# A change to a kernel

A Trainium2 kernel in raw Bass. Each change is traced through the code before it is run; then its result is given, and at the end why.

## The inputs

From the reference program:

~~~python
kernel_name = 'mk_decoder_preln_d1_seqx_r4_4fdc66'
~~~

The reference program's inputs, by name, type and shape:

~~~text
x: float32 [16, 256, 256]
ctx_1024: float32 [16, 77, 256]
L0_attn_W: float32 [256, 768]
L0_xattn_Wq: float32 [256, 256]
L0_xattn_bq: float32 [256]
L0_xattn_Wk: float32 [256, 256]
L0_xattn_bk: float32 [256]
L0_xattn_Wv: float32 [256, 256]
L0_xattn_bv: float32 [256]
L0_ffn_Wfc_s: float32 [256, 1024]
L0_ffn_bfc_s: float32 [1024]
L0_ffn_Wproj_s: float32 [1024, 256]
L0_ffn_bproj_s: float32 [256]
L0_ffn_Wr: float32 [256, 8]
L0_ffn_Wfc: float32 [8, 256, 1024]
L0_ffn_bfc: float32 [8, 1024]
L0_ffn_Wproj: float32 [8, 1024, 256]
L0_ffn_bproj: float32 [8, 256]
~~~

## The kernel

This version passes the check below. Parts that the changes do not touch are left out, as marked.

~~~python
from contextlib import ExitStack
import concourse.bass as bass
from concourse import mybir
F32 = mybir.dt.float32
F16 = mybir.dt.float16
I32 = mybir.dt.int32
U32 = mybir.dt.uint32
ALU = mybir.AluOpType
ACT = mybir.ActivationFunctionType
AX = mybir.AxisListType
ds = bass.ds
P = 128
LN_EPS = 1e-5
ATTN_EPS = 1e-6
W_SCALE = 256.0
A_SCALE = 16.0
UNSCALE = 1.0 / (W_SCALE * A_SCALE)
LAG = 4
def decoder_layer(nc, x, ctx_in, attn_w, wq_in, bq_in, wk_in, bk_in, wv_in, bv_in,
                  fc_s, bfc_s, proj_s, bproj_s, wr_in, fc, bfc, proj, bproj, out):
    B, S, D = x.shape
    CK = ctx_in.shape[1]
    E, _, H = fc.shape
    T = B * S
    TB = S // P
    TILES = T // P
    DK = D // P
    FC = H // P
    BLK = S
    NSH = T // BLK
    NRT = 2 * T // BLK + E - 1
    NBLK = NSH + NRT
    ROW = D + E + 1
    HALVES = 2 * (E + 1)
    SCALE = float(D) ** -0.5
    PADS = 3
    PAD_STEPS = NRT // PADS
    assert NRT % 4 == 3 and NRT % PADS == 0 and PAD_STEPS == B - 3
    assert S == 256 and D == 256 and H == 1024 and CK <= P
    rows_dram = nc.dram_tensor("rows_by_expert", [NRT * BLK, ROW], F32).ap()
    x2_dram = nc.dram_tensor("x2_residual", [T, D], F32).ap()
    def tiles_of(ap, b):
        return ap.rearrange("(b t p) n -> b p t n", t=TB, p=P)[ds(b, 1)].rearrange("b p t n -> p (b t) n")
    out_rows = out.rearrange("b s d -> (b s) d")
    x_rows = x.rearrange("b s d -> (b s) d")
    with ExitStack() as stack:
        def sb(name, shape, dt):
            return stack.enter_context(nc.sbuf_tensor(name, shape, dt))
        def pb(name, shape, dt=F32):
            return stack.enter_context(nc.psum_tensor(name, shape, dt))
        def sem(name):
            return stack.enter_context(nc.semaphore(name))
        w1 = sb("w1_parts", [P, HALVES * 2048], F16)
        w2 = sb("w2_parts", [P, HALVES * 2048], F16)
# ... lines 55 to 57 left out
        stage1 = sb("stage_w1", [P, 1024], F32)
        stage2 = sb("stage_w2", [P, 4, 256], F32)
# ... lines 60 to 80 left out
        max8 = sb("max8", [P, TB, 8], F32)
        max8_at = sb("max8_at", [P, TB, 8], U32)
        top = sb("top_values", [P, TILES, 2], F32)
        top_f = sb("top_experts", [P, TILES, 2], F32)
        dest = sb("dest_rows", [P, 2, TILES], I32)
        blk_expert = sb("block_expert", [P, NRT], I32)
        FW = ROW * TB + 512 + 1024 + 512 + 1024 + 512 + 256
        fbuf = sb("expert_buffers", [P, FW], F32)
        at = [0]
        def cut(n):
            at[0] += n
            return fbuf[:, at[0] - n:at[0]]
        xrow = cut(ROW * TB).rearrange("p (t w) -> p t w", t=TB)
        x2blk = cut(512).rearrange("p (t n) -> p t n", t=TB)
        xT = [cut(512).bitcast(F16).rearrange("p (k l n) -> p k l n", k=DK, l=2) for _ in range(2)]
        g32 = [cut(256) for _ in range(2)]
        gs = [cut(256).bitcast(F16).rearrange("p (l n) -> p l n", l=2) for _ in range(4)]
        ybuf = cut(512).rearrange("p (t n) -> p t n", t=TB)
        b2blk = cut(256)
        gate = [sb(f"gate{i}", [P, TB], F32) for i in range(2)]
        token = [sb(f"token{i}", [P, TB], I32) for i in range(2)]
        last = (HALVES - 6) * 2048
        tail1 = w1[:, last:last + 4 * 2048].bitcast(F32)
        tail2 = w2[:, last:last + 4 * 2048].bitcast(F32)
        regions = [[tail1, 0, 4096], [tail2, 0, 4096], [fbuf, 0, FW]]
        def lend(n, pattern=None, **dims):
            for r in regions:
                if r[2] - r[1] >= n:
                    r[1] += n
                    ap = r[0][:, r[1] - n:r[1]]
                    return ap.rearrange(pattern, **dims) if pattern else ap
            raise ValueError("no room")
# ... lines 113 to 135 left out
        flat_stage = [stage1[:, :], stage2[:, :, :].rearrange("p c n -> p (c n)")]
        route = [[tail2, 0, 4096]]
        def scratch(n):
            route[0][1] += n
            return tail2[:, route[0][1] - n:route[0][1]]
        TE = TILES * E
        def te(ap):
            return ap.rearrange("p (t e) -> p t e", e=E)
        hot = [te(scratch(TE)) for _ in range(2)]
# ... lines 145 to 188 left out
        ypair = [bank_kv, bank_st]
        rowT_ps = bank7[:, :].bitcast(F16)
        s = {}
        for name in ("proj_loaded proj_hi proj_lo const_loaded x_loaded ctx_loaded w1_loaded w2_loaded x2_stored pads_stored "
                     "ident16_set ones_set ident_set pow_set biasT_done bias_ready "
                     "sums_step stats_step var_ready rstd_ready xn1_ready xn2_ready xn3_ready "
                     "t1_done t2_done t3_done t1_copied t2_copied t1_split t2_split t3_copied "
                     "kv_done q_done expk_ready v_copied expq_ready reluk_ready reluq_ready kfeat_ready qfeat_ready "
                     "state_done state_copied attn_done z_step x1_ready "
                     "ctxT_done ctxT_copied k2v2_done k2_ready v2_ready q2_done q2_ready "
                     "scores_done smax_step smax_ready p_ready rinv_ready pT_done pT_copied pv_done x2_ready "
                     "logits_done logits_copied max_step top_step top_ready hi_step xf_ready w1_hi w2_hi w1_lo w2_lo "
                     "route_step route_iota last_w1_loaded last_w2_loaded last_hi last_lo exp_gate counts_done picked_ready routed rows_sent "
                     "up_done gelu_done g_hi g_ready down_done y_read y_ready rowT_done xT_ready "
                     "meta_taken carried xrow_loaded x2blk_loaded b2_loaded y_stored y_added").split():
            s[name] = sem(name)
        block = stack.enter_context(nc.Block())
        def live(b):
            return not isinstance(b, int) or 0 <= b < B
        def got(eng, name, b):
            eng.wait_ge(s[name], b + 1)
        def got_if(eng, name, b):
            if isinstance(b, int):
                b = min(b, B - 1)
                if b < 0:
                    return
            eng.wait_ge(s[name], b + 1)
        def apart(eng):
            eng.wait_ge(s["ones_set"], 1)
        def steps(eng, step, first, end):
            for i in range(-2, first):
                step(i)
            with eng.Fori(first, end) as i:
                step(i)
            for i in range(end, B + LAG + 1):
                step(i)
        def half_of(i):
            if isinstance(i, int) and not LAG <= i < B:
                return 2 * E + i if i in (0, 1) else None
            return i - LAG
        def part_count(i):
            if isinstance(i, int) and not LAG <= i < B:
                return min(max(i, 0), 2)
            return i - (LAG - 2)
        def stream(eng, body):
            body(0, 0, False, None)
            body(1, 1, False, "shared")
            with eng.Fori(1, NSH // 2 - 1) as j:
                for c in range(2):
                    body(2 * j + c, c, False, "shared")
            body(NSH - 2, 0, False, "shared")
            body(NSH - 1, 1, False, "shared")
            body(NSH, 0, True, "shared")
            body(NSH + 1, 1, True, "routed")
            with eng.Fori(0, (NRT - 3) // 4) as j:
                for c in range(4):
                    body(4 * j + (NSH + 2 + c), c % 2, True, "routed", at_start=c == 0)
            body(NBLK - 1, 0, True, "routed", at_start=True)
        def is_last(G):
            return isinstance(G, int) and G == NBLK - 1
        def next_kind(G, routed):
            if is_last(G):
                return None
            return "routed" if routed or (isinstance(G, int) and G == NSH - 1) else "shared"
        w1_half = fc.rearrange("e (k p) f -> (e k) p f", p=P)
        w2_half = proj.rearrange("e (h c p) n -> (e h) p c n", p=P, c=4)
        @block.sync
        def _(sp):
            def load(dst, src):
                sp.dma_start(dst, src).then_inc(s["const_loaded"], 16)
            sp.dma_start(rows[:, 0:TB, 0:D], tiles_of(x_rows, 0)).then_inc(s["x_loaded"], 16)
            for k in range(DK):
                rows_k = slice(k * P, (k + 1) * P)
                sp.dma_start(flat_stage[k][:, 0:3 * D], attn_w[rows_k, :]).then_inc(s["proj_loaded"], 16)
                sp.dma_start(flat_stage[k][:, 3 * D:4 * D], wq_in[rows_k, :]).then_inc(s["proj_loaded"], 16)
            load(wk, wk_in.rearrange("(k p) n -> p k n", p=P))
            load(wv, wv_in.rearrange("(k p) n -> p k n", p=P))
# ... lines 266 to 272 left out
            w2_shared = proj_s.rearrange("(h c p) n -> h p c n", p=P, c=4)
            def load_half(half, before):
                shared = isinstance(half, int) and half >= 2 * E
                a = w1_shared[half - 2 * E] if shared else w1_half[ds(half, 1)].rearrange("a p f -> p (a f)")
                c = w2_shared[half - 2 * E] if shared else w2_half[ds(half, 1)].rearrange("a p c n -> p (a c) n")
                sp.wait_ge(s["w1_lo"], before)
                sp.dma_start(stage1[:, :], a).then_inc(s["w1_loaded"], 16)
                sp.wait_ge(s["w2_lo"], before)
                sp.dma_start(stage2[:, :, :], c).then_inc(s["w2_loaded"], 16)
            def step(i):
                if isinstance(i, int) and i == 0:
# ... lines 284 to 293 left out
                if (isinstance(b, int) and 1 <= b < B) or not isinstance(b, int):
                    sp.wait_ge(s["x_loaded"], b * 16)
                    sp.dma_start(rows[:, ds(b * TB, TB), 0:D], tiles_of(x_rows, b)).then_inc(s["x_loaded"], 16)
                if live(i - 1):
                    b = i - 1
# ... lines 299 to 309 left out
            sp.wait_ge(s["logits_done"], B)
            sp.wait_ge(s["pads_stored"], PAD_STEPS * 16)
            def load_b2(G, e):
                sp.wait_ge(s["y_read"], G)
                src = bproj_s.rearrange("(a n) -> a n", a=1) if isinstance(e, int) else bproj[ds(e, 1)]
                sp.dma_start(b2blk, src.broadcast_to([P, D])).then_inc(s["b2_loaded"], 16)
            def finish_shared(G):
                got(sp, "y_ready", G)
                sp.dma_start(tiles_of(out_rows, G), ybuf).then_inc(s["y_stored"], 16)
            def shared_block(G):
                if isinstance(G, int) and G == 0:
                    sp.wait_ge(s["x2_stored"], B * 16)
                else:
                    sp.wait_ge(s["y_ready"], G)
                sp.dma_start(x2blk, tiles_of(x2_dram, G)).then_inc(s["x2blk_loaded"], 16)
                load_b2(G, E)
                if not (isinstance(G, int) and G == 0):
                    finish_shared(G - 1)
            for G in range(3):
                shared_block(G)
            sp.wait_ge(s["routed"], 1)
            load_half(2 * E - 4, HALVES - 4)
            with sp.Fori(1, NSH // 2 - 1) as j:
                for c in range(2):
                    shared_block(2 * j + (1 + c))
            sp.wait_ge(s["rows_sent"], 2 * TILES * 16)
            def load_rows(n):
                sp.wait_ge(s["meta_taken"], n)
                sp.dma_start(xrow, tiles_of(rows_dram, n)).then_inc(s["xrow_loaded"], 16)
            def expert_of(n):
                return sp.value_load(blk_expert[0:1, ds(n, 1)], min_val=0, max_val=E - 1)
            load_rows(0)
            shared_block(NSH - 1)
            load_rows(1)
            load_b2(NSH, expert_of(0))
            finish_shared(NSH - 1)
            with sp.Fori(1, NRT - 1) as n:
                load_rows(n + 1)
                load_b2(n + NSH, expert_of(n))
            load_b2(NRT - 1 + NSH, expert_of(NRT - 1))
        @block.gpsimd
        def _(pool):
# ... lines 352 to 356 left out
            pool.affine_select(out=ident[:, :], in_=ident[:, :], compare_op=ALU.not_equal, fill=1.0,
                               base=0, pattern=[[-1, P]], channel_multiplier=1).then_inc(s["ident_set"], 1)
            pool.memset(pad_row.bitcast(I32)[:, ROW - 1:ROW], T).then_inc(s["pow_set"], 1)
            pool.wait_ge(s["pow_set"], 3)
            pool.affine_select(out=earlier[:, :], in_=earlier[:, :], compare_op=ALU.is_gt, fill=0.0,
                               base=0, pattern=[[1, P]], channel_multiplier=-1).then_inc(s["ident_set"], 1)
            pool.wait_ge(s["ident_set"], 1)
            pool.tensor_copy(ident16[:, :], ident[:, :]).then_inc(s["ident16_set"], 1)
            def convert_lo(half, before):
                pool.wait_ge(s["w1_hi"], before + 1)
                pool.tensor_tensor(w1[:, ds(half * 2048 + 1024, 1024)], stage1[:, :], w1[:, ds(half * 2048, 1024)],
                                   ALU.subtract).then_inc(s["w1_lo"], 1)
            def step(i):
                if (half := half_of(i)) is not None:
                    convert_lo(half, part_count(i))
                if not isinstance(i, int) or i < B + LAG - 1:
                    pool.wait_ge(s["var_ready"], i + 3)
                    pool.tensor_tensor(rstd[:, :], var_eps[:, :], minus_half[:, :], ALU.pow)\
                        .then_inc(s["rstd_ready"], 1)
            steps(pool, step, LAG, B)
            pool.wait_ge(s["logits_done"], B)
            pool.wait_ge(s["xf_ready"], B)
            pool.iota(iota_i, [[0, TILES], [1, E]], base=0, channel_multiplier=0).then_inc(s["route_iota"], 1)
            pool.iota(iota_blk_i, [[1, NRT]], base=0, channel_multiplier=0).then_inc(s["route_iota"], 1)
            pool.memset(keep, 1.0).then_inc(s["route_iota"], 1)
            pool.memset(ones_e, 1.0)
            pool.wait_ge(s["route_iota"], 3)
            pool.memset(keep[:, :, 0:1], 0.0).then_inc(s["route_iota"], 1)
            pool.iota(rows_i[:, :, ROW - 1], [[P, TILES]], base=0, channel_multiplier=1)\
                .then_inc(s["route_iota"], 1)
            pool.wait_ge(s["route_iota"], 5)
            pool.wait_ge(s["routed"], 1)
            pool.wait_ge(s["pads_stored"], PAD_STEPS * 16)
            for t in range(TILES):
                for j in range(2):
                    pool.indirect_dma_start(
                        out=rows_dram, out_offset=bass.IndirectOffsetOnAxis(ap=dest[:, j, t:t + 1].bitcast(U32), axis=0),
                        in_=rows[:, t, :], in_offset=None).then_inc(s["rows_sent"], 16)
            staged = ((w1, stage1[:, :], w1_half, stage1[:, :], "w1_loaded"),
                      (w2, flat_stage[1], w2_half, stage2[:, :, :], "w2_loaded"))
            for q in range(4):
                half = 2 * E - 4 + q
                for k, (w, stage, weights, dst, loaded) in enumerate(staged):
                    hi = w[:, half * 2048:half * 2048 + 1024]
                    lo = w[:, half * 2048 + 1024:half * 2048 + 2048]
                    if q == 0:
                        pool.wait_ge(s[loaded], (HALVES - 3) * 16)
                    else:
                        pool.wait_ge(s["last_" + loaded], q * 16)
                    pool.tensor_scalar(stage, stage, W_SCALE, None, ALU.mult).then_inc(s["last_hi"], 1)
                    pool.wait_ge(s["last_hi"], 4 * q + 2 * k + 1)
                    pool.tensor_copy(hi, stage).then_inc(s["last_hi"], 1)
                    pool.wait_ge(s["last_hi"], 4 * q + 2 * k + 2)
                    pool.tensor_tensor(lo, stage, hi, ALU.subtract).then_inc(s["last_lo"], 1)
                    if q < 3:
                        pool.wait_ge(s["last_lo"], 2 * q + k + 1)
                        pool.dma_start(dst, weights[half + 1]).then_inc(s["last_" + loaded], 16)
            last_token = pool.to_reg(T - 1)
            def add_block(n, parity):
                pool.wait_ge(s["y_ready"], n + (NSH + 1))
                pool.wait_ge(s["carried"], n)
                if isinstance(n, int) and n == 0:
                    pool.wait_ge(s["y_stored"], NSH * 16)
                else:
                    pool.wait_ge(s["y_added"], n * (16 * TB))
                pool.tensor_tensor(carrier[:, :], minus_half[:, 0:1], minus_half[:, 0:1], ALU.add)\
                    .then_inc(s["carried"], 1)
                for t in range(TB):
                    pool.indirect_dma_start(
                        out=out_rows, out_offset=bass.IndirectOffsetOnAxis(ap=token[parity][:, t:t + 1].bitcast(U32), axis=0),
                        in_=ybuf[:, t, :], in_offset=None, bounds_check=last_token, oob_is_err=False,
                        compute_op=ALU.add).then_inc(s["y_added"], 16)
            add_block(0, 0)
            with pool.Fori(0, (NRT - 1) // 2) as j:
                for c in range(2):
                    add_block(2 * j + (1 + c), (1 + c) % 2)
            pool.wait_ge(s["y_added"], NRT * TB * 16)
        @block.scalar
        def _(act):
            def copy(dst, src, name):
                act.activation(dst, src, ACT.Copy).then_inc(s[name], 1)
            def convert_w1(half, before):
                act.wait_ge(s["w1_loaded"], (before + 1) * 16)
                act.activation(w1[:, ds(half * 2048, 1024)], stage1[:, :], ACT.Copy, scale=W_SCALE)
                act.activation(stage1[:, :], stage1[:, :], ACT.Copy, scale=W_SCALE).then_inc(s["w1_hi"], 1)
            def convert_w2(half, before):
                act.wait_ge(s["w2_loaded"], (before + 1) * 16)
                act.activation(w2[:, ds(half * 2048, 1024)], flat_stage[1], ACT.Copy, scale=W_SCALE)\
                    .then_inc(s["w2_hi"], 1)
            def step(i):
                if live(i):
                    got(act, "t1_done", i)
                    act.activation(xnT[0][:, :, 0, :], tr, ACT.Copy, scale=A_SCALE).then_inc(s["t1_copied"], 1)
                if live(i - 1):
                    got(act, "state_done", i - 1)
# ... lines 452 to 464 left out
                if live(i):
                    got(act, "kv_done", i)
                    got_if(act, "kfeat_ready", i - 1)
                    act.activation(expk, bank_kv[:, :, 0:D], ACT.Exp, scale=UNSCALE).then_inc(s["expk_ready"], 1)
                    got_if(act, "state_done", i - 1)
                    act.activation(kfeat, bank_kv[:, :, 0:D], ACT.Relu, scale=UNSCALE).then_inc(s["reluk_ready"], 1)
                    act.activation(vones[:, :, 0:D], bank_kv[:, :, D:2 * D], ACT.Copy, scale=UNSCALE)\
                        .then_inc(s["v_copied"], 1)
                    got(act, "q_done", i)
                    got_if(act, "qfeat_ready", i - 1)
                    act.activation(expq, qps, ACT.Exp, scale=UNSCALE).then_inc(s["expq_ready"], 1)
                if live(i - 3):
                    got(act, "pT_done", i - 3)
                    got_if(act, "pv_done", i - 4)
                    copy(probT[0:CK, :], pT_ps[0:CK, :], "pT_copied")
                if live(i - 2):
                    got(act, "t2_done", i - 2)
                    act.activation(xnT[1][:, :, 0, :], tr, ACT.Copy, scale=A_SCALE).then_inc(s["t2_copied"], 1)
                if live(i):
                    got_if(act, "attn_done", i - 1)
                    act.activation(qfeatT, qps, ACT.Relu, scale=UNSCALE).then_inc(s["reluq_ready"], 1)
                if live(i - 2):
                    got(act, "ctxT_done", i - 2)
# ... lines 488 to 509 left out
            for k in range(DK):
                op = act.activation(proj16[:, k, 0, :], flat_stage[k], ACT.Copy, scale=W_SCALE)
            op.then_inc(s["proj_hi"], 1)
            steps(act, step, LAG + 1, B)
            act.wait_ge(s["route_step"], 1)
            act.activation(edlog, dlog, ACT.Exp).then_inc(s["exp_gate"], 1)
            def body(G, parity, routed, before, at_start=False):
                e = E
                if routed:
                    e = act.value_load(blk_expert[0:1, ds(G - NSH, 1)], min_val=0, max_val=E - 1)
                for f in range(FC):
                    got(act, "up_done", FC * G + f)
                    if not (isinstance(G, int) and FC * G + f < 2):
                        act.wait_ge(s["g_ready"], FC * G + (f - 1))
                    bias = bias_cols[:, ds(e * FC + f, 1)]
                    act.activation(g32[f % 2], hid[f % 2][:, 0:BLK], ACT.Gelu_apprx_tanh, bias=bias,
                                   scale=UNSCALE).then_inc(s["gelu_done"], 1)
                    if f == 5 and not is_last(G):
                        got(act, "rowT_done", G + 1)
                        copy(xT[1 - parity].rearrange("p k l n -> p (k l n)"), rowT_ps, "xT_ready")
            act.wait_ge(s["logits_done"], B)
            stream(act, body)
        @block.vector
        def _(dve):
            route_count = [0]
            def chain(op, name, count, own=False):
                op.then_inc(s[name], 1)
                if own:
                    apart(dve)
                dve.wait_ge(s[name], count)
            def layer_norm(n, b):
                got_if(dve, f"t{n + 1}_done", b - 1)
                if n == 2:
                    got_if(dve, "xf_ready", b - 1)
                for t in range(TB):
                    r = rows[:, ds(b * TB + t, 1), 0:D].rearrange("p a n -> p (a n)")
                    op = dve.tensor_scalar(xn[n][:, t, :], r, mv[:, n, t, 0:1],
                                           rstd[:, n * TB + t:n * TB + t + 1], ALU.subtract, ALU.mult)
                op.then_inc(s[f"xn{n + 1}_ready"], 1)
            def split_lo(n):
                dve.scalar_tensor_tensor(xnT[n][:, :, 1, :], tr, A_SCALE, xnT[n][:, :, 0, :], ALU.mult, ALU.subtract)\
                    .then_inc(s[f"t{n + 1}_split"], 1)
            def step(i):
# ... lines 553 to 569 left out
                if live(i - 3):
# ... lines 571 to 573 left out
                    chain(dve.reduce_max(nmax[:, :], sc_ps, AX.X, negate=True), "smax_step", b + 1)
                    dve.tensor_scalar(nbias[:, :], nmax[:, :], SCALE, None, ALU.mult).then_inc(s["smax_ready"], 1)
                if live(i - 4):
                    b = i - 4
# ... lines 578 to 657 left out
            def then(op):
                route_count[0] += 1
                chain(op, "route_step", route_count[0])
            def over_e(ap):
                return ap.rearrange("p (t a) -> p t a", a=1).broadcast_to([P, TILES, E])
# ... lines 663 to 672 left out
            def route(part):
                if part == 0:
                    dve.wait_ge(s["exp_gate"], 1)
                    then(dve.tensor_scalar(gden, edlog, 1.0, None, ALU.add))
                    then(dve.reciprocal(g1, gden))
                elif part == 1:
                    then(dve.tensor_tensor(g2, g1, edlog, ALU.mult))
                    dve.tensor_tensor(gated, hot[0], over_e(g1), ALU.mult)
                elif part == 2:
                    then(dve.tensor_tensor(chosen, hot[1], over_e(g2), ALU.mult))
                    then(dve.tensor_tensor(rows[:, :, D:D + E], gated, chosen, ALU.add))
                elif part == 3:
                    dve.wait_ge(s["counts_done"], 1)
                    then(dve.tensor_copy(totals, count_ps[:, 1, :].rearrange("p (t e) -> p e t", e=E)))
                elif part == 4:
                    then(dve.tensor_tensor_scan(upto.rearrange("p e t -> p (e t)"), keep.rearrange("p e t -> p (e t)"),
                                                totals.rearrange("p e t -> p (e t)"), 0.0, ALU.mult, ALU.add))
                elif part == 5:
                    then(dve.tensor_scalar(nblk_i, upto[:, :, TILES - 1], float(BLK - 1), None, ALU.add))
                    then(dve.tensor_scalar(nblk_i2, nblk_i, BLK.bit_length() - 1, None, ALU.logical_shift_right))
                    then(dve.tensor_copy(nblk, nblk_i2))
                elif part == 6:
                    then(dve.tensor_tensor_scan(blk_end, ones_e, nblk, 0.0, ALU.mult, ALU.add))
                    then(dve.tensor_tensor(first_row, blk_end, nblk, ALU.subtract))
                elif part == 7:
                    dve.tensor_tensor(base, upto, totals, ALU.subtract)
                elif part == 8:
                    then(dve.tensor_tensor(past, iota_blk.rearrange("p (n a) -> p n a", a=1).broadcast_to([P, NRT, E]),
                                           blk_end.rearrange("p (a e) -> p a e", a=1).broadcast_to([P, NRT, E]),
                                           ALU.is_ge))
                elif part == 9:
                    then(dve.tensor_reduce(blk_f, past, AX.X, ALU.add))
                    dve.tensor_scalar(blk_expert[:, :], blk_f, float(E - 1), None, ALU.min)
                elif part == 10:
                    then(dve.scalar_tensor_tensor(
                        base, first_row.rearrange("p (e a) -> p e a", a=1).broadcast_to([P, E, TILES]), float(BLK),
                        base, ALU.mult, ALU.add))
                elif part == 11:
                    then(dve.tensor_tensor(place, te(count_ps[:, 0, :]), base.rearrange("p e t -> p t e"), ALU.add))
                elif part < 16:
                    j = (part - 12) // 2
                    if part % 2 == 0:
                        then(dve.tensor_tensor(chosen, place, hot[j], ALU.mult))
                    else:
                        then(dve.tensor_reduce(dest_f[:, j, :], chosen, AX.X, ALU.add))
                    if part == 15:
                        dve.tensor_copy(dest[:, :, :], dest_f).then_inc(s["routed"], 1)
            def evacuate(G, parity, shared):
                dve.wait_ge(s["down_done"], FC * (G + 1))
                dve.wait_ge(s["b2_loaded"], 16 * (G + 1))
                if not (isinstance(G, int) and G == 0):
                    if shared or (isinstance(G, int) and G == NSH):
                        dve.wait_ge(s["y_stored"], 16 * G)
                    else:
                        dve.wait_ge(s["y_added"], (16 * TB) * (G - NSH))
                for t in range(TB):
                    op = dve.scalar_tensor_tensor(ybuf[:, t, :], ypair[parity][:, t, 0:D], UNSCALE, b2blk,
                                                  ALU.mult, ALU.add)
                op.then_inc(s["y_read"], 1)
                dve.wait_ge(s["y_read"], G + 1)
                if shared:
                    dve.wait_ge(s["x2blk_loaded"], 16 * (G + 1))
                    dve.tensor_tensor(ybuf, ybuf, x2blk, ALU.add).then_inc(s["y_ready"], 1)
                else:
                    for t in range(TB):
                        op = dve.tensor_scalar(ybuf[:, t, :], ybuf[:, t, :], gate[parity][:, t:t + 1], None, ALU.mult)
                    op.then_inc(s["y_ready"], 1)
            def body(G, parity, routed, before, at_start=False):
                for f in range(FC):
                    c = FC * G + f
                    got(dve, "gelu_done", c)
                    if not (isinstance(c, int) and c < 4):
                        dve.wait_ge(s["down_done"], c - 3)
                    g = gs[f % 4]
                    chain(dve.tensor_scalar(g[:, 0, :], g32[f % 2], A_SCALE, None, ALU.mult), "g_hi", c + 1)
                    dve.scalar_tensor_tensor(g[:, 1, :], g32[f % 2], A_SCALE, g[:, 0, :], ALU.mult, ALU.subtract)\
                        .then_inc(s["g_ready"], 1)
                    if isinstance(G, int) and G < 2:
                        route(FC * G + f)
                    if f == 2 and not (isinstance(G, int) and G == 0):
                        evacuate(G - 1, 1 - parity, shared=before == "shared")
                    if f == 6 and next_kind(G, routed) == "routed":
                        n = G + (1 - NSH)
                        expert = dve.value_load(blk_expert[0:1, ds(n, 1)], min_val=0, max_val=E - 1)
                        got(dve, "rowT_done", G + 1)
                        if not (isinstance(n, int) and n < 2):
                            dve.wait_ge(s["y_added"], (n - 1) * (16 * TB))
                        dve.tensor_copy(gate[1 - parity][:, :],
                                        xrow[:, :, ds(expert + D, 1)].rearrange("p t a -> p (t a)"))
                        dve.tensor_copy(token[1 - parity][:, :], xrow[:, :, ROW - 1].bitcast(I32))\
                            .then_inc(s["meta_taken"], 1)
            dve.wait_ge(s["xf_ready"], B)
            stream(dve, body)
            evacuate(NBLK - 1, 0, shared=False)
        @block.tensor
        def _(pe):
            def tile(t):
                return slice(t * P, (t + 1) * P)
            def transpose_norm(n):
                for t in range(TB):
                    for k in range(DK):
                        op = pe.transpose(tr[:, k, tile(t)], xn[n][:, t, tile(k)], ident[:, :])
                return op
            PASSES = ((0, 0), (0, 1), (1, 0))
            def project_q(dst, first, x):
                for m in range(DK):
                    for k in range(DK):
                        for a, c in PASSES:
                            op = pe.matmul(dst[:, m, :], proj16[:, k, c, first + m * P:first + (m + 1) * P],
                                           x[:, k, a, :], start=(k, a, c) == (0, 0, 0), stop=(k, a, c) == (DK - 1, 1, 0))
                return op
            def transpose_rows(source):
                for k in range(DK):
                    for part in range(2):
                        for t in range(TB):
                            at = ((k * 2 + part) * TB + t) * P
                            op = pe.transpose(rowT_ps[:, at:at + P], source(t, part, k), ident16[:, :])
                op.then_inc(s["rowT_done"], 1)
            def shared_source(G):
                def source(t, part, k):
                    at = part * D + k * P
                    return rows16[:, ds(G * TB + t, 1), at:at + P].rearrange("p a n -> p (a n)")
                return source
# ... lines 796 to 905 left out
            def routed_source(t, part, k):
                at = part * D + k * P
                return xrow16[:, t, at:at + P]
            def up(G, parity, e, f):
                c = FC * G + f
                if not (isinstance(c, int) and c < 2):
                    pe.wait_ge(s["gelu_done"], c - 1)
                x = xT[parity]
                for k in range(DK):
                    w_hi, w_lo = (w1[:, ds(e * 4096 + (k * 2048 + part * 1024 + f * P), P)] for part in range(2))
                    pe.matmul(hid[f % 2][:, 0:BLK], w_hi, x[:, k, 0, :], start=k == 0, stop=False)
                    pe.matmul(hid[f % 2][:, 0:BLK], w_hi, x[:, k, 1, :], start=False, stop=False)
                    op = pe.matmul(hid[f % 2][:, 0:BLK], w_lo, x[:, k, 0, :], start=False, stop=k == DK - 1)
                op.then_inc(s["up_done"], 1)
            def down(G, parity, e, f):
                c = FC * G + f
                got(pe, "g_ready", c)
# ... lines 923 to 927 left out
                    y = ypair[parity][:, t, 0:D]
                    pe.matmul(y, g[:, 0, tile(t)], w_hi, start=f == 0, stop=False)
                    pe.matmul(y, g[:, 0, tile(t)], w_lo, start=False, stop=False)
                    op = pe.matmul(y, g[:, 1, tile(t)], w_hi, start=False, stop=f == FC - 1)
                op.then_inc(s["down_done"], 1)
            held = [E]
            def body(G, parity, routed, before, at_start=False):
                def expert_of(n):
                    return pe.value_load(blk_expert[0:1, ds(n, 1)], min_val=0, max_val=E - 1)
                if isinstance(G, int) and G == NSH:
                    pe.wait_ge(s["routed"], 1)
                    pe.wait_ge(s["last_lo"], 8)
                e = expert_of(G - NSH) if routed else E
                if before != "routed":
                    e_before = E
                else:
                    e_before = expert_of(G - (NSH + 1)) if at_start else held[0]
                held[0] = e
                for f in range(FC):
                    if f == 0:
                        got(pe, "xT_ready", G)
                    up(G, parity, e, f)
                    if f >= 2:
                        down(G, parity, e, f - 2)
                    elif before is not None:
                        down(G - 1, 1 - parity, e_before, FC - 2 + f)
                    if f == 1 and isinstance(G, int) and G == 0:
                        pe.wait_ge(s["x2_ready"], B)
                        pe.wait_ge(s["logits_copied"], B)
                        pe.wait_ge(s["xf_ready"], B)
                        pe.wait_ge(s["ident_set"], 2)
                        pe.wait_ge(s["ones_set"], 1)
                        pe.wait_ge(s["picked_ready"], 1)
                        pe.matmul(count_ps[:, 0, :], earlier[:, :], picked, start=True, stop=True)
                        pe.matmul(count_ps[:, 1, :], ones16[:, :], picked, start=True, stop=True)\
                            .then_inc(s["counts_done"], 1)
                    if f == 4 and not is_last(G):
                        if next_kind(G, routed) == "routed":
                            pe.wait_ge(s["xrow_loaded"], 16 * (G + (2 - NSH)))
                            transpose_rows(routed_source)
                        else:
                            transpose_rows(shared_source(G + 1))
                if is_last(G):
                    for f in range(FC - 2, FC):
                        down(G, parity, e, f)
            pe.wait_ge(s["w1_lo"], HALVES - 4)
            pe.wait_ge(s["w2_lo"], HALVES - 4)
            stream(pe, body)
_INS = ['x', 'ctx_1024', 'L0_attn_W', 'L0_xattn_Wq', 'L0_xattn_bq', 'L0_xattn_Wk', 'L0_xattn_bk', 'L0_xattn_Wv',
        'L0_xattn_bv', 'L0_ffn_Wfc_s', 'L0_ffn_bfc_s', 'L0_ffn_Wproj_s', 'L0_ffn_bproj_s', 'L0_ffn_Wr',
        'L0_ffn_Wfc', 'L0_ffn_bfc', 'L0_ffn_Wproj', 'L0_ffn_bproj']
def kernel(**inputs):
# ... lines 980 to 984 left out
    for name in _INS:
        a = np.ascontiguousarray(inputs[name])
        arrays["in_" + name] = a
        args.append(nc.dram_tensor("in_" + name, a.shape, mybir.dt.from_np(a.dtype), kind="ExternalInput").ap())
    out = nc.dram_tensor("out", inputs["x"].shape, F32, kind="ExternalOutput").ap()
# ... lines 990 to 993 left out
~~~

## The check

Each version is built for the chip and then run in the instruction-level simulator with its race detector on. The run must end, and the outputs must be finite and agree with the reference within bounds. A version can fail by a data race, a semaphore race, a deadlock, NaN or inf, wrong values, a read of memory that it has not written, or a refusal by the build. The simulator fills memory that was never written with NaN and refuses most reads of bytes that still belong to an earlier tile. The race detector takes semaphore waits and drains, with what follows from them, as order. Queue order serves between TensorE's matmuls and transposes, except in the row-tile case below; on another engine it does not order a compute instruction's write after an earlier compute instruction's read, whatever the distance. It also counts as data races, when nothing orders them, two engines on one PSUM bank and 32-partition quadrant, reads included; two matmuls from different row tiles of one tiling mode into one bank and quadrant; and two Pool instructions in which different Q7 cores both read or both write the same 16 partitions, the cores being counted from each operand's start partition. A wait on an engine's compute instruction covers its earlier compute instructions. Most reads of SBUF or PSUM bytes last written under another tensor's name are refused, padding included.

## Change 1, to the kernel above

~~~diff
--- before.py
+++ after.py
@@ -16,6 +16,9 @@
 A_SCALE = 16.0
 UNSCALE = 1.0 / (W_SCALE * A_SCALE)
 LAG = 4
+SLOTS = 4
+LAST = 4
+CONVERT_FROM = 3
 def decoder_layer(nc, x, ctx_in, attn_w, wq_in, bq_in, wk_in, bk_in, wv_in, bv_in,
                   fc_s, bfc_s, proj_s, bproj_s, wr_in, fc, bfc, proj, bproj, out):
     B, S, D = x.shape
@@ -33,6 +36,9 @@
     ROW = D + E + 1
     HALVES = 2 * (E + 1)
     SCALE = float(D) ** -0.5
+    CONVERT_END = 8
+    LOOPS = (NRT - 4) // SLOTS
+    assert CONVERT_FROM + LAST < CONVERT_END < NSH - 2 and CONVERT_END % 2 == 0
     PADS = 3
     PAD_STEPS = NRT // PADS
     assert NRT % 4 == 3 and NRT % PADS == 0 and PAD_STEPS == B - 3
@@ -84,7 +90,7 @@
         top_f = sb("top_experts", [P, TILES, 2], F32)
         dest = sb("dest_rows", [P, 2, TILES], I32)
         blk_expert = sb("block_expert", [P, NRT], I32)
-        FW = ROW * TB + 512 + 1024 + 512 + 1024 + 512 + 256
+        FW = ROW * TB + 512 + 1024 + 512 + 1024 + 1024 + 256
         fbuf = sb("expert_buffers", [P, FW], F32)
         at = [0]
         def cut(n):
@@ -95,10 +101,10 @@
         xT = [cut(512).bitcast(F16).rearrange("p (k l n) -> p k l n", k=DK, l=2) for _ in range(2)]
         g32 = [cut(256) for _ in range(2)]
         gs = [cut(256).bitcast(F16).rearrange("p (l n) -> p l n", l=2) for _ in range(4)]
-        ybuf = cut(512).rearrange("p (t n) -> p t n", t=TB)
+        ybuf = [cut(512).rearrange("p (t n) -> p t n", t=TB) for _ in range(2)]
         b2blk = cut(256)
         gate = [sb(f"gate{i}", [P, TB], F32) for i in range(2)]
-        token = [sb(f"token{i}", [P, TB], I32) for i in range(2)]
+        token = [sb(f"token{i}", [P, TB], I32) for i in range(SLOTS)]
         last = (HALVES - 6) * 2048
         tail1 = w1[:, last:last + 4 * 2048].bitcast(F32)
         tail2 = w2[:, last:last + 4 * 2048].bitcast(F32)
@@ -198,9 +204,9 @@
                      "ctxT_done ctxT_copied k2v2_done k2_ready v2_ready q2_done q2_ready "
                      "scores_done smax_step smax_ready p_ready rinv_ready pT_done pT_copied pv_done x2_ready "
                      "logits_done logits_copied max_step top_step top_ready hi_step xf_ready w1_hi w2_hi w1_lo w2_lo "
-                     "route_step route_iota last_w1_loaded last_w2_loaded last_hi last_lo exp_gate counts_done picked_ready routed rows_sent "
+                     "route_step route_iota exp_gate counts_done picked_ready routed rows_sent "
                      "up_done gelu_done g_hi g_ready down_done y_read y_ready rowT_done xT_ready "
-                     "meta_taken carried xrow_loaded x2blk_loaded b2_loaded y_stored y_added").split():
+                     "meta_taken carried xrow_loaded x2blk_loaded b2_loaded y_stored0 y_stored1 y_added").split():
             s[name] = sem(name)
         block = stack.enter_context(nc.Block())
         def live(b):
@@ -232,18 +238,21 @@
             return i - (LAG - 2)
         def stream(eng, body):
             body(0, 0, False, None)
-            body(1, 1, False, "shared")
-            with eng.Fori(1, NSH // 2 - 1) as j:
+            for G in range(1, CONVERT_END):
+                body(G, G % 2, False, "shared")
+            with eng.Fori(CONVERT_END // 2, NSH // 2 - 1) as j:
                 for c in range(2):
-                    body(2 * j + c, c, False, "shared")
+                    body(2 * j + c, c, False, "shared", prior=j + (c - 1))
             body(NSH - 2, 0, False, "shared")
             body(NSH - 1, 1, False, "shared")
             body(NSH, 0, True, "shared")
-            body(NSH + 1, 1, True, "routed")
-            with eng.Fori(0, (NRT - 3) // 4) as j:
-                for c in range(4):
-                    body(4 * j + (NSH + 2 + c), c % 2, True, "routed", at_start=c == 0)
-            body(NBLK - 1, 0, True, "routed", at_start=True)
+            for n in range(1, 3):
+                body(NSH + n, n % 2, True, "routed", slot=n)
+            with eng.Fori(0, LOOPS) as j:
+                for c in range(SLOTS):
+                    body(SLOTS * j + (NSH + 3 + c), (3 + c) % 2, True, "routed", at_start=c == 0, slot=(3 + c) % SLOTS)
+            for n in range(3 + LOOPS * SLOTS, NRT):
+                body(NSH + n, n % 2, True, "routed", at_start=n == 3 + LOOPS * SLOTS, slot=n % SLOTS)
         def is_last(G):
             return isinstance(G, int) and G == NBLK - 1
         def next_kind(G, routed):
@@ -313,10 +322,10 @@
                 sp.wait_ge(s["y_read"], G)
                 src = bproj_s.rearrange("(a n) -> a n", a=1) if isinstance(e, int) else bproj[ds(e, 1)]
                 sp.dma_start(b2blk, src.broadcast_to([P, D])).then_inc(s["b2_loaded"], 16)
-            def finish_shared(G):
+            def finish_shared(G, parity):
                 got(sp, "y_ready", G)
-                sp.dma_start(tiles_of(out_rows, G), ybuf).then_inc(s["y_stored"], 16)
-            def shared_block(G):
+                sp.dma_start(tiles_of(out_rows, G), ybuf[parity]).then_inc(s[f"y_stored{parity}"], 16)
+            def shared_block(G, parity):
                 if isinstance(G, int) and G == 0:
                     sp.wait_ge(s["x2_stored"], B * 16)
                 else:
@@ -324,14 +333,16 @@
                 sp.dma_start(x2blk, tiles_of(x2_dram, G)).then_inc(s["x2blk_loaded"], 16)
                 load_b2(G, E)
                 if not (isinstance(G, int) and G == 0):
-                    finish_shared(G - 1)
-            for G in range(3):
-                shared_block(G)
+                    finish_shared(G - 1, 1 - parity)
+            for G in range(CONVERT_FROM):
+                shared_block(G, G % 2)
             sp.wait_ge(s["routed"], 1)
-            load_half(2 * E - 4, HALVES - 4)
-            with sp.Fori(1, NSH // 2 - 1) as j:
+            for q in range(LAST):
+                load_half(2 * E - LAST + q, HALVES - LAST + q)
+                shared_block(CONVERT_FROM + q, (CONVERT_FROM + q) % 2)
+            with sp.Fori((CONVERT_FROM + LAST - 1) // 2, NSH // 2 - 1) as j:
                 for c in range(2):
-                    shared_block(2 * j + (1 + c))
+                    shared_block(2 * j + (1 + c), (1 + c) % 2)
             sp.wait_ge(s["rows_sent"], 2 * TILES * 16)
             def load_rows(n):
                 sp.wait_ge(s["meta_taken"], n)
@@ -339,10 +350,10 @@
             def expert_of(n):
                 return sp.value_load(blk_expert[0:1, ds(n, 1)], min_val=0, max_val=E - 1)
             load_rows(0)
-            shared_block(NSH - 1)
+            shared_block(NSH - 1, (NSH - 1) % 2)
             load_rows(1)
             load_b2(NSH, expert_of(0))
-            finish_shared(NSH - 1)
+            finish_shared(NSH - 1, (NSH - 1) % 2)
             with sp.Fori(1, NRT - 1) as n:
                 load_rows(n + 1)
                 load_b2(n + NSH, expert_of(n))
@@ -392,44 +403,28 @@
                     pool.indirect_dma_start(
                         out=rows_dram, out_offset=bass.IndirectOffsetOnAxis(ap=dest[:, j, t:t + 1].bitcast(U32), axis=0),
                         in_=rows[:, t, :], in_offset=None).then_inc(s["rows_sent"], 16)
-            staged = ((w1, stage1[:, :], w1_half, stage1[:, :], "w1_loaded"),
-                      (w2, flat_stage[1], w2_half, stage2[:, :, :], "w2_loaded"))
-            for q in range(4):
-                half = 2 * E - 4 + q
-                for k, (w, stage, weights, dst, loaded) in enumerate(staged):
-                    hi = w[:, half * 2048:half * 2048 + 1024]
-                    lo = w[:, half * 2048 + 1024:half * 2048 + 2048]
-                    if q == 0:
-                        pool.wait_ge(s[loaded], (HALVES - 3) * 16)
-                    else:
-                        pool.wait_ge(s["last_" + loaded], q * 16)
-                    pool.tensor_scalar(stage, stage, W_SCALE, None, ALU.mult).then_inc(s["last_hi"], 1)
-                    pool.wait_ge(s["last_hi"], 4 * q + 2 * k + 1)
-                    pool.tensor_copy(hi, stage).then_inc(s["last_hi"], 1)
-                    pool.wait_ge(s["last_hi"], 4 * q + 2 * k + 2)
-                    pool.tensor_tensor(lo, stage, hi, ALU.subtract).then_inc(s["last_lo"], 1)
-                    if q < 3:
-                        pool.wait_ge(s["last_lo"], 2 * q + k + 1)
-                        pool.dma_start(dst, weights[half + 1]).then_inc(s["last_" + loaded], 16)
             last_token = pool.to_reg(T - 1)
-            def add_block(n, parity):
+            def add_block(n, slot):
                 pool.wait_ge(s["y_ready"], n + (NSH + 1))
                 pool.wait_ge(s["carried"], n)
                 if isinstance(n, int) and n == 0:
-                    pool.wait_ge(s["y_stored"], NSH * 16)
+                    for parity in range(2):
+                        pool.wait_ge(s[f"y_stored{parity}"], NSH // 2 * 16)
                 else:
                     pool.wait_ge(s["y_added"], n * (16 * TB))
                 pool.tensor_tensor(carrier[:, :], minus_half[:, 0:1], minus_half[:, 0:1], ALU.add)\
                     .then_inc(s["carried"], 1)
                 for t in range(TB):
                     pool.indirect_dma_start(
-                        out=out_rows, out_offset=bass.IndirectOffsetOnAxis(ap=token[parity][:, t:t + 1].bitcast(U32), axis=0),
-                        in_=ybuf[:, t, :], in_offset=None, bounds_check=last_token, oob_is_err=False,
+                        out=out_rows, out_offset=bass.IndirectOffsetOnAxis(ap=token[slot][:, t:t + 1].bitcast(U32), axis=0),
+                        in_=ybuf[slot % 2][:, t, :], in_offset=None, bounds_check=last_token, oob_is_err=False,
                         compute_op=ALU.add).then_inc(s["y_added"], 16)
             add_block(0, 0)
-            with pool.Fori(0, (NRT - 1) // 2) as j:
-                for c in range(2):
-                    add_block(2 * j + (1 + c), (1 + c) % 2)
+            with pool.Fori(0, (NRT - 3) // SLOTS) as j:
+                for c in range(SLOTS):
+                    add_block(SLOTS * j + (1 + c), (1 + c) % SLOTS)
+            for n in range(NRT - 2, NRT):
+                add_block(n, n % SLOTS)
             pool.wait_ge(s["y_added"], NRT * TB * 16)
         @block.scalar
         def _(act):
@@ -513,7 +508,10 @@
             steps(act, step, LAG + 1, B)
             act.wait_ge(s["route_step"], 1)
             act.activation(edlog, dlog, ACT.Exp).then_inc(s["exp_gate"], 1)
-            def body(G, parity, routed, before, at_start=False):
+            def convert_last(half, w, stage, loaded, done):
+                act.wait_ge(s[loaded], (HALVES - 2 * E + half + 1) * 16)
+                act.activation(w[:, half * 2048:half * 2048 + 1024], stage, ACT.Copy, scale=W_SCALE).then_inc(s[done], 1)
+            def body(G, parity, routed, before, at_start=False, slot=0, prior=None):
                 e = E
                 if routed:
                     e = act.value_load(blk_expert[0:1, ds(G - NSH, 1)], min_val=0, max_val=E - 1)
@@ -527,6 +525,12 @@
                     if f == 5 and not is_last(G):
                         got(act, "rowT_done", G + 1)
                         copy(xT[1 - parity].rearrange("p k l n -> p (k l n)"), rowT_ps, "xT_ready")
+                    if isinstance(G, int) and 0 <= G - CONVERT_FROM < LAST:
+                        half = 2 * E - LAST + G - CONVERT_FROM
+                        if f == 1:
+                            convert_last(half, w1, stage1[:, :], "w1_loaded", "w1_hi")
+                        elif f == 3:
+                            convert_last(half, w2, flat_stage[1], "w2_loaded", "w2_hi")
             act.wait_ge(s["logits_done"], B)
             stream(act, body)
         @block.vector
@@ -717,27 +721,37 @@
                         then(dve.tensor_reduce(dest_f[:, j, :], chosen, AX.X, ALU.add))
                     if part == 15:
                         dve.tensor_copy(dest[:, :, :], dest_f).then_inc(s["routed"], 1)
-            def evacuate(G, parity, shared):
+            def evacuate(G, parity, shared, prior=None):
                 dve.wait_ge(s["down_done"], FC * (G + 1))
                 dve.wait_ge(s["b2_loaded"], 16 * (G + 1))
                 if not (isinstance(G, int) and G == 0):
-                    if shared or (isinstance(G, int) and G == NSH):
-                        dve.wait_ge(s["y_stored"], 16 * G)
+                    if isinstance(G, int) and G in (NSH, NSH + 1):
+                        dve.wait_ge(s[f"y_stored{parity}"], 16 * (NSH // 2))
+                    elif shared:
+                        if not (isinstance(G, int) and G < 2):
+                            dve.wait_ge(s[f"y_stored{parity}"], 16 * prior)
                     else:
-                        dve.wait_ge(s["y_added"], (16 * TB) * (G - NSH))
+                        dve.wait_ge(s["y_added"], (16 * TB) * (G - (NSH + 1)))
                 for t in range(TB):
-                    op = dve.scalar_tensor_tensor(ybuf[:, t, :], ypair[parity][:, t, 0:D], UNSCALE, b2blk,
+                    op = dve.scalar_tensor_tensor(ybuf[parity][:, t, :], ypair[parity][:, t, 0:D], UNSCALE, b2blk,
                                                   ALU.mult, ALU.add)
                 op.then_inc(s["y_read"], 1)
                 dve.wait_ge(s["y_read"], G + 1)
                 if shared:
                     dve.wait_ge(s["x2blk_loaded"], 16 * (G + 1))
-                    dve.tensor_tensor(ybuf, ybuf, x2blk, ALU.add).then_inc(s["y_ready"], 1)
+                    dve.tensor_tensor(ybuf[parity], ybuf[parity], x2blk, ALU.add).then_inc(s["y_ready"], 1)
                 else:
                     for t in range(TB):
-                        op = dve.tensor_scalar(ybuf[:, t, :], ybuf[:, t, :], gate[parity][:, t:t + 1], None, ALU.mult)
+                        op = dve.tensor_scalar(ybuf[parity][:, t, :], ybuf[parity][:, t, :], gate[parity][:, t:t + 1], None, ALU.mult)
                     op.then_inc(s["y_ready"], 1)
-            def body(G, parity, routed, before, at_start=False):
+            def split_last(half, w, stage, ready, done, chunk):
+                dve.wait_ge(s[ready], HALVES - 2 * E + half + 1)
+                cols = slice(chunk * 512, chunk * 512 + 512)
+                op = dve.scalar_tensor_tensor(w[:, half * 2048 + 1024:half * 2048 + 2048][:, cols], stage[:, cols], W_SCALE,
+                                              w[:, half * 2048:half * 2048 + 1024][:, cols], ALU.mult, ALU.subtract)
+                if chunk == 1:
+                    op.then_inc(s[done], 1)
+            def body(G, parity, routed, before, at_start=False, slot=-1, prior=None):
                 for f in range(FC):
                     c = FC * G + f
                     got(dve, "gelu_done", c)
@@ -750,16 +764,22 @@
                     if isinstance(G, int) and G < 2:
                         route(FC * G + f)
                     if f == 2 and not (isinstance(G, int) and G == 0):
-                        evacuate(G - 1, 1 - parity, shared=before == "shared")
+                        evacuate(G - 1, 1 - parity, shared=before == "shared", prior=(G - 1) // 2 if isinstance(G, int) else prior)
+                    if isinstance(G, int) and 0 <= G - CONVERT_FROM < LAST:
+                        half = 2 * E - LAST + G - CONVERT_FROM
+                        if f in (4, 5):
+                            split_last(half, w1, stage1[:, :], "w1_hi", "w1_lo", f - 4)
+                        elif f in (6, 7):
+                            split_last(half, w2, flat_stage[1], "w2_hi", "w2_lo", f - 6)
                     if f == 6 and next_kind(G, routed) == "routed":
                         n = G + (1 - NSH)
                         expert = dve.value_load(blk_expert[0:1, ds(n, 1)], min_val=0, max_val=E - 1)
                         got(dve, "rowT_done", G + 1)
-                        if not (isinstance(n, int) and n < 2):
-                            dve.wait_ge(s["y_added"], (n - 1) * (16 * TB))
+                        if not (isinstance(n, int) and n < SLOTS):
+                            dve.wait_ge(s["y_added"], (n - (SLOTS - 1)) * (16 * TB))
                         dve.tensor_copy(gate[1 - parity][:, :],
                                         xrow[:, :, ds(expert + D, 1)].rearrange("p t a -> p (t a)"))
-                        dve.tensor_copy(token[1 - parity][:, :], xrow[:, :, ROW - 1].bitcast(I32))\
+                        dve.tensor_copy(token[(slot + 1) % SLOTS][:, :], xrow[:, :, ROW - 1].bitcast(I32))\
                             .then_inc(s["meta_taken"], 1)
             dve.wait_ge(s["xf_ready"], B)
             stream(dve, body)
@@ -931,12 +951,13 @@
                     op = pe.matmul(y, g[:, 1, tile(t)], w_hi, start=False, stop=f == FC - 1)
                 op.then_inc(s["down_done"], 1)
             held = [E]
-            def body(G, parity, routed, before, at_start=False):
+            def body(G, parity, routed, before, at_start=False, slot=0, prior=None):
                 def expert_of(n):
                     return pe.value_load(blk_expert[0:1, ds(n, 1)], min_val=0, max_val=E - 1)
                 if isinstance(G, int) and G == NSH:
                     pe.wait_ge(s["routed"], 1)
-                    pe.wait_ge(s["last_lo"], 8)
+                    pe.wait_ge(s["w1_lo"], HALVES)
+                    pe.wait_ge(s["w2_lo"], HALVES)
                 e = expert_of(G - NSH) if routed else E
                 if before != "routed":
                     e_before = E
~~~

### Trace

1. Hunks in order.
 - Constants SLOTS, LAST, CONVERT_FROM, CONVERT_END, LOOPS.
 - `FW` grows by 512 words; `ybuf` becomes two buffers; `token` becomes four.
 - Semaphores `last_*` go; `y_stored` becomes `y_stored0`/`y_stored1`.
 - `stream` is regrouped and passes `slot` and `prior`.
 - SP: stores by parity, and four `load_half` calls interleaved with shared blocks 3 to 6.
 - Pool: the conversion of the last halves goes; `add_block` takes a slot.
 - ACT: `convert_last`. DVE: `split_last`, new waits in `evacuate`, new token index and wait. PE: waits on `w1_lo`/`w2_lo`.

2. Numbers. `PAD_STEPS == B - 3` with NRT = 2B + E - 1 = 3(B - 3) gives B = E + 8. With E = 8: B = NSH = 16, NRT = 39, NBLK = 55, HALVES = 18, LOOPS = 35//4 = 8. The assertion 7 < 8 < 14 holds, and 39 % 4 = 3.

3. Coverage of `stream`. The shared ints are G = 0..7, the loop j = 4..6 gives 8..13, then 14 and 15. Routed: n = 0, then 1 and 2, loop 3..34, tail 35..38. Every block appears once. Parity `(3 + c) % 2` matches n = 4j + 3 + c. On PE `at_start` is set at c = 0, where `held` would be stale, and at n = 35; elsewhere `held` is the preceding body's register. The coverage is right.

4. Weight counts. For q = 0, half = 12 and `before` = 14: SP waits `w1_lo` ≥ 14, the early total. The load raises `w1_loaded` to 15*16; `convert_last` waits (18 - 16 + 12 + 1)*16 = 240. It raises `w1_hi` to 15, and `split_last` waits 15. Chunk 1 raises `w1_lo` to 15, which releases q = 1. The last value is 18, which PE awaits at G = NSH. The hi part is fp16(256·stage) and the lo part is 256·stage minus hi, from an unscaled stage. The values agree.

5. Does the interleaving deadlock? Body 3 on ACT needs load q = 0 at f = 1. SP reaches it after `shared_block(2)` (`y_ready` ≥ 2, given in body 2 at f = 2) and `routed` (body 1). Load q = 1 needs `w1_lo` ≥ 15 and `w2_lo` ≥ 15, given in body 3 at f = 5 and f = 7, and `shared_block(3)` before it needs `y_ready` ≥ 3, given in body 3 at f = 2. `evacuate(3)` in body 4 needs x2 and b2 of block 3, already issued. Bodies 5 and 6 repeat this. The SP loop range(3, 7) issues 7..14, then 15. There is no cycle.

6. Are the halves 12..15 still in use as `tail1`/`tail2` when converted? SP loads only after `routed`, DVE's last routing instruction, which follows `counts_done` and `exp_gate`. Other lent users sit in left-out lines, so only this much can be said.

7. `y_stored` by parity. `evacuate(2)` waits 16*1 on `y_stored0`; the store of block 0 is issued in `shared_block(1)`. In the loop, body 2j + c evacuates 2j + c - 1, whose half is j - 1 for c = 0 and j for c = 1, equal to `prior=j + (c - 1)`. Block 15 waits 7*16 on `y_stored1`, for blocks 1, 3, ..., 13. Blocks NSH and NSH + 1 wait 8*16. One store per semaphore is in flight, because the next of that parity needs the previous one's count. This matches the Trainium skill's DMA page, which asks for one semaphore per in-flight slot.

8. Routed reuse of `ybuf`. `evacuate(NSH + 2)` waits `y_added` ≥ 32*(18 - 17) = 32, so block 0's adds have landed before `ybuf[0]` is rewritten. Pool serialises blocks through `y_added` ≥ 32n. Pool's loop covers n = 1..36 and the tail 37 and 38, slots n % 4, and `ybuf[slot % 2]` is the right parity.

9. `gate` has two buffers, yet the wait now trails by four blocks. Block n's write in body n - 1 at f = 6 follows `evacuate` of n - 2 at f = 2, which reads the same buffer on DVE. Between them `chain(... "g_hi", c + 1)` at f = 3 waits on a later DVE instruction, so the read is covered. No race.

10. `token` by slot. DVE writes `token[(slot + 1) % SLOTS]` in body G for n = G + 1 - NSH. By hand:
 - G = 15: `body(NSH - 1, 1, False, "shared")` has the default `slot=-1`, n = 0, so token[0]. Right.
 - G = 16: `body(NSH, 0, True, "shared")` passes no slot. The default -1 gives token[0], with n = 1. Pool reads n = 1 from token[1].
 - G = 17: slot = 1, n = 2, token[2]. G = 18: slot = 2, n = 3, token[3].
 - G = 19: slot = 3, n = 4, token[0]. G = 20: slot = 0, n = 5, token[1].
 Does any other line write token[1] before Pool's `add_block(1, 1)`? No other write of `token` is printed, and the diff's other edits do not touch it. So block 1's tokens overwrite block 0's, and token[1] is first written for n = 5.

11. Ordering of that overwrite. n = 1 < SLOTS, so no wait precedes it. `add_block(0, 0)` waits `y_ready` ≥ 17, given by `evacuate(16)` in body 17 at f = 2, after body 16's f = 6. The overwrite therefore always precedes Pool's read, with DVE's increment covering it. This is no race: block 0's results are added with block 1's row numbers on every schedule. Its own 256 tokens lose their term, and block 1's tokens gain a foreign one. In the padded slots the token is T, which is skipped.

12. Then `add_block(1, 1)` reads token[1] unwritten. The write for n = 5 waits `y_added` ≥ (5 - 3)*32 = 64, that is until block 1's adds have landed, so the read surely comes first and is also no race. The bytes are the simulator's NaN fill, taken as U32 row numbers. As a bit pattern such as 0x7fc00000 that exceeds `bounds_check=last_token`, and `oob_is_err=False` drops the row without an error. The values written into `out` stay finite, being `ybuf` data. If instead the simulator refuses the unwritten offsets, the ending is a read of unwritten memory. From n = 2 on, slots agree.

13. Space. The growth is 2048 bytes plus 16 for tokens. Printed large parts: w1 and w2 147456, stages 8192, `fbuf` 4882*4 = 19528; `rows`, if [P, 32, 265] F32, 33920. That makes 209096 of about 212,800, but its declaration and others are left out, so the total cannot be formed. A refusal by the build stays possible.

14. Operands: `split_last` is a DVE op with F32 and F16 SBUF inputs and a float immediate, and `convert_last` is an ACT copy with a scale; both are legal. `split_last`'s w reads follow `w1_hi`/`w2_hi`.

15. Weighing. The certain fault is the missing slot at body NSH: block 0 scattered to block 1's tokens, met first, and block 1 scattered through an unwritten index buffer. The forecast is wrong values, since out-of-range indices are dropped silently; the rival is a refusal of the unwritten read of token[1], with a space refusal as the smaller alternative.

Verdict before the run: it gives wrong values (chance of passing: 3 in 100).

### Result

The version read memory that it had not written, or went out of bounds.

~~~text
RuntimeError: Attempt to read data for sbuf tensor token1 (id: 39) accessed memory that's uninitialized
~~~

## Trying a fix

Step 10 found it, and step 12 names the refused read as the alternative ending: `add_block(1, 1)` reads tensor `token1` before its first write, because `body(NSH, 0, True, "shared")` keeps DVE's default `slot=-1`. The repair passes `slot=0` there; the other printed `stream` calls give the right slots.

~~~diff
--- before.py
+++ after.py
@@ -246,5 +246,5 @@
             body(NSH - 2, 0, False, "shared")
             body(NSH - 1, 1, False, "shared")
-            body(NSH, 0, True, "shared")
+            body(NSH, 0, True, "shared", slot=0)
             for n in range(1, 3):
                 body(NSH + n, n % 2, True, "routed", slot=n)
~~~

Body NSH now writes `token[1]` for n = 1, before the `y_ready` increment to 18 that releases `add_block(1, 1)`, and block 0 keeps `token[0]`. The first reuse, n = 4, waits `y_added` ≥ 32, so block 0's adds have landed. No count or size changes, and the run got past the build's space limit. The remaining risk is a race or a misplaced lent area in a left-out line, later than the first failure; a pass is expected. Chance of passing: 89 in 100.

The patched version passed the check.

The pass bears out the cause: with `slot=0` in that one call the check accepts the kernel, and the race and the misplaced lent area that the forecast kept open did not show. The patch cures the fault. It adds no wait, gives up no part of the change, and leaves no other printed `stream` call to mend. The change's hunks were tested only together, and the patched version was not run on a chip.

## Why change 1 failed

The check's own rule decides: most reads of memory never written are refused, and here the read of the row numbers in `token1` is. The message names `token1` but no instruction; in the printed code only `add_block` reads `token`, and `add_block(1, 1)` is the first to read `token[1]`.

Before the change, `token[1 - parity]` took its index from `parity`, which every `body` call passes outright.

A chip would be harmed (not run): by the code, block 0's results are added to block 1's rows, whatever token[1] holds.

The trace in hindsight. Steps 10 to 12 found the cause; step 12 left the ending open and step 15 chose wrongly. Step 12 let the NaN fill serve as row numbers: "exceeds `bounds_check=last_token`, and `oob_is_err=False` drops the row". That assumed the simulator lets an indirect DMA read unwritten offsets. The check's text already lists "a read of memory that it has not written" as a failure in itself, and `bounds_check` judges an index only after it is read. The refusal stops the run before any output is compared, so the wrong sums of step 11 could not be reported first.

Step 9 is right: `chain(... "g_hi", c + 1)` at f = 3 orders the gate write after the read. Step 13's possible space refusal did not occur, since the run reached an execution error.

To carry over. When a rotating buffer gets more slots and the slot comes from a defaulted argument, list every call, those at phase changes above all, with the slot written and the slot the consumer reads. Under this check an unwritten index buffer fails at its read, before any bounds check can drop the index.
